# Two-layer graph network over 16 graphs with adjacency keep masks

A Trainium2 kernel in raw Bass, and a series of changes to it. Each change is traced through the code, then its result is given.

The kernel handles 16 graphs of 1024 nodes in scopes run one after another, among them `setup`, `layer0`, `changed`, three passes of layer 1 and `final`. In `layer0` all engines walk one plan that interleaves the layer's arithmetic with a dilation which writes a keep mask per graph, and `dilate_all` runs only if `changed` finds unsettled rows. The layer 1 passes stream each graph through rotating SBUF slots: sp loads and stores, pe does matmuls and transposes into PSUM, and act and dve normalise and evacuate. Within a scope counted semaphores order the engines, and a result read on the engine that wrote it is waited for as well. Most scopes take their semaphores from two banks of 76, and sp clears one bank while the other is in use.

## The inputs

The reference program's inputs, by name, type and shape:

~~~text
x: float32 [16, 1024, 128]
adj: float32 [16, 1024, 1024]
nodemask: int32 [16, 1024]
L0_gnn_W0: float32 [128, 128]
L0_gnn_b0: float32 [128]
L0_gnn_W1: float32 [128, 128]
L0_gnn_b1: float32 [128]
L0_gnn_W2: float32 [128, 128]
L0_gnn_b2: float32 [128]
L1_gnn_Wr1: float32 [128, 128]
L1_gnn_Wx1: float32 [128, 128]
L1_gnn_b1: float32 [128]
L1_gnn_g1: float32 [128]
L1_gnn_be1: float32 [128]
L1_gnn_Wr2: float32 [128, 128]
L1_gnn_Wx2: float32 [128, 128]
L1_gnn_b2: float32 [128]
L1_gnn_g2: float32 [128]
L1_gnn_be2: float32 [128]
L1_gnn_Wr3: float32 [128, 128]
L1_gnn_Wx3: float32 [128, 128]
L1_gnn_b3: float32 [128]
L1_gnn_g3: float32 [128]
L1_gnn_be3: float32 [128]
L1_gnn_Wl: float32 [384, 128]
L1_gnn_bl: float32 [128]
~~~

## The kernel

This version passes the check below. Parts that the changes do not touch are left out, as marked.

~~~python
from contextlib import ExitStack
import numpy as np
import concourse.bass as bass
from concourse import mybir
F32 = mybir.dt.float32
F32R = mybir.dt.float32r
F16 = mybir.dt.float16
BF16 = mybir.dt.bfloat16
FP8 = mybir.dt.float8e4
U8 = mybir.dt.uint8
I32 = mybir.dt.int32
ALU = mybir.AluOpType
ACT = mybir.ActivationFunctionType
AXX = mybir.AxisListType.X
G = 16
N = 1024
D = 128
NK = 8
BANK = 76
MAGIC = 8388608.0
ONE8 = 56.0
ROUNDS = [2, 3, 4, 6, 6, 3, 3, 8]
Q = 4
QUADS = G // Q
BLOCKS = QUADS * NK
PER_QUAD = sum(ROUNDS)
UNITS = [(2 * (u // 6) + u % 2, u % 6 // 2) for u in range(3 * G)]
ORDER = [G - 2, G - 1] + list(range(G - 2))
def bc(ap, n):
    return ap.unsqueeze(2).to_broadcast([ap.shape[0], ap.shape[1], n])
def blk(k):
    return slice(k * 128, k * 128 + 128)
def half(j):
    return slice(j * 512, j * 512 + 512)
def flat2(t):
    return t[:].rearrange("p k d -> p (k d)")
def over_rows(row):
    return row.unsqueeze(1).to_broadcast([128, NK, 128])
class Scope:
    def __init__(self, nc, ctx, name, bank=None):
        self.nc, self.ctx, self.name, self.bank, self.taken = nc, ctx, name, bank, 0
    def sb(self, name, shape, dt=F32):
        return self.ctx.enter_context(self.nc.sbuf_tensor(f"{self.name}_{name}", shape, dt))
    def ps(self, name, shape, dt=F32):
        return self.ctx.enter_context(self.nc.psum_tensor(f"{self.name}_{name}", shape, dt))
    def sems(self, names):
        names = names.split()
        if self.bank is None:
            return {n: self.ctx.enter_context(self.nc.semaphore(f"{self.name}_{n}")) for n in names}
        first, self.taken = self.taken, self.taken + len(names)
        assert self.taken <= len(self.bank)
        return dict(zip(names, self.bank[first:]))
def run(nc, pe=None, act=None, dve=None, pool=None, sp=None):
    with nc.Block() as block:
        if pe:
            block.tensor(pe)
        if act:
            block.scalar(act)
        if dve:
            block.vector(dve)
        if pool:
            block.gpsimd(pool)
        if sp:
            block.sync(sp)
def clear(e, bank):
    nums = [s.num for s in bank]
    e.sem_clear(range(nums[0], nums[-1] + 1))
def build(nc, A):
    with ExitStack() as top:
        def sb(name, shape, dt=F32):
            return top.enter_context(nc.sbuf_tensor(name, shape, dt))
        C = {}
        C["ident"] = sb("ident", [128, 128])
# ... lines 74 to 82 left out
        C["flags"] = sb("flags", [128, 128])
        C["flag"] = sb("flag", [128, 1], I32)
        S = {}
        for n in ("x1", "z1", "z2", "ag1", "ag2"):
            S[n] = nc.dram_tensor(f"scr_{n}", [G, 128, N], F32, kind="Internal").ap()
        S["keep"] = nc.dram_tensor("scr_keep", [G, NK, 128, N], U8, kind="Internal").ap()
        C["bank"] = [[top.enter_context(nc.semaphore(f"bank{b}_{i}")) for i in range(BANK)] for b in range(2)]
        C["adj"] = [sb(f"adj{i}", [128, NK, N]) for i in range(2)]
        setup(nc, A, C)
        layer0(nc, A, C, S)
        unsettled = changed(nc, C)
        with nc.If(unsettled > 0):
            dilate_all(nc, A, C, S)
# ... lines 96 to 108 left out
        C["z3"] = [C["adj"][g // NK][:, g % NK, :] for g in range(G)]
        C["part"] = [C["adj"][2 + g // NK][:, g % NK, :] for g in range(G)]
        layer1_third(nc, A, C, S)
        final(nc, A, C, S)
def setup(nc, A, C):
    with ExitStack() as ctx:
        P = Scope(nc, ctx, "s", C["bank"][1])
        S = P.sems("mask ident low upper mine fills")
        mi = P.sb("mi", [128, 128], I32)
        t = P.sb("t", [128, 2, 128])
        def sp(e):
            e.dma_start(mi[:], A["mask"]).then_inc(S["mask"], 16)
            e.wait_ge(S["mask"], 16)
# ... lines 122 to 154 left out
def weights(nc, A, C):
    with ExitStack() as ctx:
        P = Scope(nc, ctx, "w")
        S = P.sems("loads")
        def sp(e):
            e.dma_start(C["W"][:], A["W"]).then_inc(S["loads"], 16)
            e.dma_start(C["rows"][:], A["rows"].partition_broadcast(128)).then_inc(S["loads"], 16)
            e.dma_start(C["cols"][:], A["cols"]).then_inc(S["loads"], 16)
            e.wait_ge(S["loads"], 48)
# ... lines 164 to 167 left out
def col8(t, g):
    return t[:, g * NK:g * NK + NK]
class DilationPlan:
    def __init__(self, out):
        self.out, self.pend, self.signs = out, [], []
        self.fills, self.filled, self.rows = [(k, i, h) for k in range(NK) for i in range(Q) for h in range(2)], 0, 0
        self.stages, todo = [], []
        def add(width, *step):
            self.stages.append((width, bool(todo) and todo.pop(0), len(self.stages) % 2, step))
        for r in range(2 * Q):
            add(1.0, "rowload")
        for r in range(3):
            add(1.0, "idle")
        for n in range(BLOCKS):
            if n + 1 < BLOCKS:
                todo.extend([True] * (2 * Q))
            K = ROUNDS[n % NK]
            for i in range(Q):
                add(1, "start", n, i)
            for r in range(K):
                add(0.9, "rule", n, r)
                add(0.9, "drop", n, r)
            add(0.5, "check", n)
            for i in range(Q):
                add(1.15, "wide", n, i)
            if n % NK == NK - 1:
                add(1.0, "settle")
                for m in range(Q * NK):
                    add(1, "mask", n // NK * Q * NK + m)
# ... lines 197 to 238 left out
def layer0_plan():
# ... lines 240 to 254 left out
    def flush():
        out.extend(late)
        late.clear()
# ... lines 258 to 295 left out
    return out
def round_of(n, r):
    return PER_QUAD * (n // NK) + sum(ROUNDS[:n % NK]) + r
def lows(n, i):
    return (Q * (NK - 1)) * (n // NK) + Q * (n % NK - 1) + i + 1
def ticks(n, r):
    return 9 * round_of(n, r) + n + (1 if r else 0)
def layer0(nc, A, C, S):
    with ExitStack() as ctx:
        P = Scope(nc, ctx, "a", C["bank"][0])
        E = P.sems("w xl xld xs tln relu ph hr sq cl nrm rn vn tnh nh nl cos ew agg ev tpost xadd "
                   "bst bag lnsd lnrs lnr " + " ".join(f"adj{i}{k}" for i in range(2) for k in range(NK)))
        T = P.sems("ats0 ats1 at af0 af1 af2 sign low au x ct ru vr sd v8 wd av b1 rw tr kp kps0 kps1")
        W, rows = P.sb("W", [128, 3, 128]), P.sb("rows", [128, 3, 128])
        adj = C["adj"]
        xt = P.sb("x", [128, NK, 128])
# ... lines 312 to 323 left out
        AT = [P.sb(f"AT{i}", [128, NK, N], FP8) for i in range(Q)]
        R = [P.sb(f"R{i}", [128, NK, N], FP8) for i in range(Q)]
# ... lines 326 to 329 left out
        X = [P.sb(f"X{i}", [128, 128], FP8) for i in range(Q)]
# ... lines 331 to 342 left out
        def rank(i):
            return Dp[:, i // 2, (i % 2) * 144:(i % 2) * 144 + 144]
        def fill_of(f):
            quad, r = divmod(f, 2 * Q * NK)
            k, r = divmod(r, 2 * Q)
            return quad, k, r // 2, r % 2
        def row_of(r):
            n, c = divmod(r, 2 * Q)
            return n, c // 2, c % 2
        def sp(e):
            clear(e, C["bank"][1])
            e.dma_start(W[:], A["W"][:, 0:3, :]).then_inc(E["w"], 16)
            e.dma_start(rows[:], A["rows"][0:3, :].partition_broadcast(128)).then_inc(E["w"], 16)
            for kind, *a in plan:
                if kind == "adjload":
                    g, k = a
                    if g > 1:
                        e.wait_ge(E["ew"], 16 * (6 * (g // 2 - 1) + 4 + g % 2) + 2 * k + 2)
                    e.dma_start(adj[g % 2][:, k, :], A["adjT"][g, blk(k), :]).then_inc(E[f"adj{g % 2}{k}"], 16)
                elif kind == "lnload":
                    g, = a
                    if g:
                        e.wait_ge(E["tnh"], 6 * (g // 2) + g % 2)
                    e.dma_start(flat2(tmp), A["x"][g]).then_inc(E["xl"], 16)
                elif kind == "xfirst":
                    e.dma_start(flat2(xt), A["x"][a[0]]).then_inc(E["xld"], 16)
                elif kind == "xload":
                    g, = a
                    if g == 0:
                        e.wait_ge(E["lnr"], 2)
                    else:
                        e.wait_ge(E["xs"], 16 * g)
                    e.dma_start(flat2(xt), A["x"][g]).then_inc(E["xld"], 16)
                elif kind == "postb":
                    g = UNITS[a[0]][0]
                    e.wait_ge(E["xadd"], g + 1)
                    e.dma_start(S["x1"][g], flat2(xt)).then_inc(E["xs"], 16)
                elif kind == "fill":
                    f, = a
                    quad, k, i, h = fill_of(f)
                    if f > 1:
                        e.wait_ge(T["at"], f - 1)
                    e.dma_start(ats[h][:], A["adjT"][quad * Q + i][half(h), blk(k)].rearrange(
                        "(q p) n -> p q n", p=128)).then_inc(T[f"ats{h}"], 16)
                elif kind == "row":
                    r, = a
                    n, i, j = row_of(r)
                    if r > 2:
                        e.wait_ge(T["sign"], r - 2)
                    e.dma_start(af[r % 3][:], A["adj"][n // NK * Q + i, blk(n % NK), half(j)]).then_inc(
                        T[f"af{r % 3}"], 16)
                elif kind == "mask":
                    m, = a
                    e.wait_ge(T["kp"], 2 * m + 2)
                    e.dma_start(S["keep"][m // NK, m % NK], kp[m % 2][:].bitcast(U8)).then_inc(T[f"kps{m % 2}"], 16)
            e.wait_ge(E["xs"], 16 * G)
            e.wait_ge(T["kps0"], 16 * G * NK // 2)
            e.wait_ge(T["kps1"], 16 * G * NK // 2)
        def pool(e):
            for kind, *a in plan:
                if kind == "fill":
                    f, = a
                    quad, k, i, h = fill_of(f)
                    e.wait_ge(T[f"ats{h}"], 16 * (f // 2 + 1))
                    if quad:
                        e.wait_ge(T["wd"], 8 * (8 * (quad - 1) + k) + 2 * i + 2)
                    e.tensor_scalar(AT[i][:, 4 * h:4 * h + 4, blk(k)].bitcast(U8), ats[h][:], 0.0, ONE8,
                                    ALU.is_gt, ALU.mult).then_inc(T["at"], 1)
        def pe(e):
# ... lines 412 to 415 left out
            def count(i, src):
                e.matmul(rank(i)[:, 0:129], src, C["U2"][:, 0:129], start=True, stop=True).then_inc(T["ct"], 1)
            for kind, *a in plan:
                if kind == "lnc":
                    g, = a
                    e.wait_ge(E["lnr"], g + 1)
                    if g == 1:
                        e.wait_ge(E["nl"], 1)
# ... lines 424 to 519 left out
        def act(e):
            for kind, *a in plan:
# ... lines 522 to 531 left out
                elif kind == "hb":
                    u, = a
                    H = Hr[u % 2]
# ... lines 535 to 585 left out
        def dve(e):
# ... lines 587 to 589 left out
            for kind, *a in plan:
                if kind == "lna":
# ... lines 592 to 597 left out
                    if g:
                        e.wait_ge(E["bag"], NK * g)
                        e.wait_ge(E["lnr"], g)
                    for k in range(NK):
                        e.bn_stats(lnst[:, k, :], x[:, k, :]).then_inc(E["bst"], 1)
                    for k in range(NK):
                        e.wait_ge(E["bst"], NK * g + k + 1)
                        e.bn_aggr(lnmv[:, k, :], lnst[:, k, :]).then_inc(E["bag"], 1)
                elif kind == "lnb":
                    g, = a
# ... lines 608 to 613 left out
                    for k in range(NK):
                        t = e.tensor_scalar(tmp[:, k, :], x[:, k, :], lnmv[:, k, 0:1], lnrs[:, k:k + 1],
                                            ALU.subtract, ALU.mult)
                    t.then_inc(E["lnr"], 1)
                elif kind == "hb":
                    u, = a
# ... lines 620 to 622 left out
                    if u > 1:
                        e.wait_ge(E["agg"], 16 * (u - 2) + 16)
                    e.tensor_tensor(Hr[u % 2][:], pp[:], over_rows(rows[:, UNITS[u][1], :]), ALU.add).then_inc(E["hr"], 1)
                elif kind == "hc":
                    u, = a
                    e.wait_ge(E["sq"], u + 1)
                    if u:
                        e.wait_ge(E["nrm"], u)
                    e.tensor_scalar(s2[:], ss[:], 1e-24, None, ALU.max).then_inc(E["cl"], 1)
                elif kind == "hd":
                    u, = a
                    e.wait_ge(E["nrm"], u + 1)
                    if u:
                        e.wait_ge(E["vn"], u)
# ... lines 637 to 642 left out
                    e.tensor_tensor(nl[u % 2][:], flat2(pp), nh[u % 2][:].bitcast(F32), ALU.subtract).then_inc(E["nl"], 1)
                elif kind == "cos":
                    idx, = a
                    u, k, j = idx // 16, idx % 16 // 2, idx % 2
                    g, i = UNITS[u]
                    e.wait_ge(E["cos"], idx + 1)
                    if idx > 2:
                        e.wait_ge(E["agg"], idx - 2)
                    if i == 0 and j == 0:
                        e.wait_ge(E[f"adj{g % 2}{k}"], 16 * (g // 2 + 1))
                    e.tensor_tensor(ew[idx % 3][:], adj[g % 2][:, k, half(j)], cos[j][:], ALU.mult).then_inc(E["ew"], 1)
                elif kind == "postb":
                    g = UNITS[a[0]][0]
                    e.wait_ge(E["tpost"], g + 1)
                    e.wait_ge(E["xld"], 16 * (g + 2))
                    e.tensor_tensor(xt[:], pp[:], xt[:], ALU.add).then_inc(E["xadd"], 1)
                elif kind == "start":
                    n, i = a
                    quad, k = divmod(n, NK)
                    ab = Ab[Q * (n % 2) + i]
                    e.wait_ge(T["at"], 64 * quad + 8 * k + 2 * i + 2)
                    if k:
                        e.wait_ge(T["rw"], 8 * (n - 1) + 2 * i + 2)
                        e.tensor_tensor(AT[i][:, 0:k, blk(k)], AT[i][:, 0:k, blk(k)], R[i][:, 0:k, blk(k)],
                                        ALU.is_gt, saturate=False).then_inc(T["low"], 1)
                    e.wait_ge(T["sign"], 8 * n + 2 * i + 2)
                    if n or i:
                        e.wait_ge(T["x"], Q * n + i)
                    e.scalar_tensor_tensor(Au[:], ab[:, blk(k)], 0.0, C["tri"][:], ALU.max, ALU.mult,
                                           saturate=False).then_inc(T["au"], 1)
                    e.wait_ge(T["au"], Q * n + i + 1)
                    if n:
                        e.wait_ge(T["sd"], Q * (round_of(n, 0) - 1) + i + 1)
                    e.scalar_tensor_tensor(X[i][:], AT[i][:, k, blk(k)], 2.0, Au[:], ALU.mult, ALU.subtract,
                                           saturate=False).then_inc(T["x"], 1)
                elif kind == "rule":
                    n, r = a
                    t0, g0, k = ticks(n, r), n // NK * Q, n % NK
                    mv = mv4[:, g0:g0 + Q, k]
                    e.wait_ge(T["ct"], Q * (round_of(n, r) + 1))
                    if r == 0:
                        if n:
                            e.wait_ge(T["rw"], 8 * n)
                        e.tensor_copy(base[:], Dv[:, :, :, 132:134]).then_inc(T["ru"], 1)
                        t0 += 1
# ... lines 688 to 724 left out
                elif kind == "row_out":
# ... lines 726 to 730 left out
                    e.scalar_tensor_tensor(R[i][:, k, half(j)], v[c % 3][:], sm["sf"][:, i:i + 1],
                                           Ab[Q * (n % 2) + i][:, half(j)], ALU.not_equal, ALU.is_lt,
                                           saturate=False).then_inc(T["rw"], 1)
                elif kind == "mask":
                    m, = a
# ... lines 736 to 743 left out
def changed(nc, C):
    with ExitStack() as ctx:
        P = Scope(nc, ctx, "n")
        S = P.sems("sums total")
# ... lines 748 to 754 left out
            e.wait_ge(S["total"], 1)
            e.tensor_copy(C["flag"][:], ps[:])
        run(nc, pe=pe, dve=dve)
    return nc.values_load(C["flag"][0:1, 0:1], min_val=0, max_val=128 * 128 * 128)
def dilate_all(nc, A, C, S):
    with ExitStack() as ctx:
        P = Scope(nc, ctx, "g", C["bank"][1])
        E = P.sems("load at sign low x rank rule vr sd wd av b1 row tr kp")
        mi, mf, mv = P.sb("mi", [128, NK], I32), P.sb("mf", [128, NK]), P.sb("mv", [128, NK])
        AT, R = P.sb("AT", [128, NK, N], FP8), P.sb("R", [128, NK, N], FP8)
        ats, af = P.sb("ats", [128, NK, 128]), P.sb("af", [128, N])
        Ab, Au, X = P.sb("Ab", [128, N], FP8), P.sb("Au", [128, 128], FP8), P.sb("X", [128, 128], FP8)
        Sd, kp = P.sb("Sd", [128, 128], FP8), P.sb("kp", [128, N], FP8)
# ... lines 768 to 770 left out
        Dp = P.ps("D", [128, 2, 512])
        def stage(pe=None, act=None, dve=None, pool=None, sp=None):
            run(nc, pe, act, dve, pool, sp)
            for s in E.values():
# ... lines 775 to 801 left out
        with nc.Fori(0, G) as g:
            def graph(t):
                return t[bass.ds(g, 1)]
            def prepare(k):
                def sp(e):
                    if k == 0:
                        e.dma_start(mi[:], A["mask"][:, bass.ds(g * NK, NK)]).then_inc(E["load"], 16)
                    e.dma_start(ats[:], graph(A["adjT"]).rearrange("o n m -> (o n) m")[:, blk(k)].rearrange(
                        "(q p) n -> p q n", p=128)).then_inc(E["load"], 16)
                    e.dma_start(af[:], graph(A["adj"]).rearrange("o n m -> (o n) m")[blk(k), :]).then_inc(E["load"], 16)
                    e.wait_ge(E["load"], 48 if k == 0 else 32)
                def pool(e):
                    e.wait_ge(E["load"], 48 if k == 0 else 32)
                    e.tensor_scalar(AT[:, :, blk(k)].bitcast(U8), ats[:], 0.0, ONE8, ALU.is_gt,
                                    ALU.mult).then_inc(E["at"], 1)
                def act(e):
                    e.wait_ge(E["load"], 48 if k == 0 else 32)
                    e.activation(Ab[:], af[:], ACT.Sign, saturate=False).then_inc(E["sign"], 1)
                def dve(e):
# ... lines 821 to 856 left out
                def pe(e):
                    recount(e)
# ... lines 859 to 900 left out
                def sp(e):
                    e.wait_ge(E["kp"], 2)
                    e.dma_start(graph(S["keep"])[:, q].rearrange("o p n -> (o p) n"),
                                kp[:].bitcast(U8)).then_inc(E["load"], 16)
                    e.wait_ge(E["load"], 16)
# ... lines 906 to 914 left out
def adj_rows(A, g):
    return A["adjT"][g].rearrange("(k p) n -> p k n", p=128)
def fold(P, C, stats, l):
    E = P.sems("f_ag f_sd f_rs f_s f_ms f_t f_tb f_pv")
# ... lines 919 to 928 left out
    def dve(e, stats_done, count):
# ... lines 930 to 939 left out
        if l < 3:
            e.wait_ge(E["f_t"], 1)
            e.tensor_scalar(tb[:], C["onesf"][:], t, None, ALU.mult).then_inc(E["f_tb"], 1)
            e.wait_ge(E["f_pv"], 1)
            e.tensor_copy(C["rows"][:, 6, :], pv[:])
            e.tensor_scalar(C["W"][:, w, :], C["W"][:, w, :], s, None, ALU.mult)
    return pe, act, dve
def layer1_first(nc, A, C, S):
    with ExitStack() as ctx:
        P = Scope(nc, ctx, "b", C["bank"][1])
        E = P.sems("x0 x1 kp0 kp1 " + " ".join(f"adj{s}{c}" for s in range(3) for c in range(4))
                   + " bst bag lnsd lnrs lnr hr mk ds ag ev th hT tz zt bs zst0 zst1 a1st dgp dgm dgr dgc"
                   " pr1 pr2 c f sq cl nrm rn rm zr")
        adj = C["adj"]
        kp = [P.sb(f"kp{i}", [128, NK, N], FP8) for i in range(2)]
        x = [P.sb(f"x{i}", [128, NK, 128]) for i in range(2)]
# ... lines 956 to 970 left out
        def use_h(n):
            return 2 * n - 1 if n else 0
        def use_z(n):
            return 2 * n + 2 if n < G - 1 else 2 * G - 1
        def sp(e):
            def load(n):
                if n > 1:
                    e.wait_ge(E["hr"], n - 1)
                e.dma_start(flat2(x[n % 2]), S["x1"][ORDER[n]]).then_inc(E[f"x{n % 2}"], 16)
                if n > 1:
                    e.wait_ge(E["mk"], 8 * (n - 1))
                e.dma_start(kp[n % 2][:].bitcast(U8), S["keep"][ORDER[n]].rearrange("k p n -> p k n")).then_inc(
                    E[f"kp{n % 2}"], 16)
                if n > 2:
                    e.wait_ge(E["ag"], 2 * use_z(n - 3) + 2)
                    e.wait_ge(E["ds"], 7 * (n - 2))
                if n > 1:
                    for c in range(4):
                        e.dma_start(adj[n % 3][:, 2 * c:2 * c + 2, :],
                                    adj_rows(A, ORDER[n])[:, 2 * c:2 * c + 2, :]).then_inc(E[f"adj{n % 3}{c}"], 16)
            load(0)
            load(1)
            clear(e, C["bank"][0])
            load(2)
            for n in range(1, G + 1):
                m = n - 1
                e.wait_ge(E["zt"], m + 1)
                e.dma_start(S["z1"][ORDER[m]], zT[m % 2][:]).then_inc(E[f"zst{m % 2}"], 16)
                e.wait_ge(E["ev"], 2 * use_z(m) + 2)
                e.dma_start(S["ag1"][ORDER[m]], a1[:]).then_inc(E["a1st"], 16)
                if n + 2 < G:
                    load(n + 2)
            e.wait_ge(E["zst0"], 16 * G // 2)
            e.wait_ge(E["zst1"], 16 * G // 2)
            e.wait_ge(E["a1st"], 16 * G)
        def pe(e):
            def agg(n, src, use):
                for j in range(2):
                    if use:
# ... lines 1010 to 1016 left out
            for n in range(G + 1):
# ... lines 1018 to 1025 left out
                if n:
                    m = n - 1
                    e.wait_ge(E["zr"], m + 1)
                    e.wait_ge(E["c"], m + 1)
                    for k in range(NK):
# ... lines 1031 to 1051 left out
        def act(e):
            def ln(n):
                e.wait_ge(E["bag"], NK * (n + 1))
                e.activation(lnsd[:], lnmv[:, :, 1], ACT.Sqrt, bias=C["eps"][:, 0:1]).then_inc(E["lnsd"], 1)
                e.wait_ge(E["lnr"], n + 1)
                if n > 1:
                    e.wait_ge(E["th"], n - 1)
                e.activation(h[n % 2][:], x[n % 2][:], ACT.Relu).then_inc(E["hr"], 1)
            ln(0)
            for n in range(G + 1):
# ... lines 1062 to 1080 left out
                    if m:
                        e.wait_ge(E["a1st"], 16 * m)
                    for j in range(2):
                        e.wait_ge(E["ag"], 2 * use_z(m) + j + 1)
                        e.activation(a1[:, half(j)], acc[j][:], ACT.Copy).then_inc(E["ev"], 1)
                if n < G:
                    if n:
                        e.wait_ge(E["cl"], n)
                    if n > 1:
                        e.wait_ge(E["ag"], 2 * use_z(n - 2) + 2)
                    for k in range(NK):
                        e.wait_ge(E["f"], 8 * n + k + 1)
                        t = e.activation(z[n % 2][:, k, :], o[n % 2][:, k, :], ACT.Square, accum_out=ss[:, k:k + 1])
                    t.then_inc(E["sq"], 1)
                    e.wait_ge(E["cl"], n + 1)
                    e.activation(s3[:], s2[:], ACT.Sqrt).then_inc(E["nrm"], 1)
                    e.wait_ge(E["rm"], n + 1)
                    for k in range(NK):
                        t = e.activation(z[n % 2][:, k, :], o[n % 2][:, k, :], ACT.Relu, scale=rm[:, k:k + 1])
                    t.then_inc(E["zr"], 1)
            fold_act(e)
        def dve(e):
            def prep(n):
                xb, b, c = x[n % 2], adj[n % 3], kp[n % 2]
                e.wait_ge(E[f"x{n % 2}"], 16 * (n // 2 + 1))
                if n:
                    e.wait_ge(E["bag"], NK * n)
                    e.wait_ge(E["lnr"], n)
                for k in range(NK):
                    e.bn_stats(lnst[:, k, :], xb[:, k, :]).then_inc(E["bst"], 1)
                for k in range(NK):
                    e.wait_ge(E["bst"], NK * n + k + 1)
                    e.bn_aggr(lnmv[:, k, :], lnst[:, k, :]).then_inc(E["bag"], 1)
                e.wait_ge(E["lnsd"], n + 1)
                e.reciprocal(lnrs[:], lnsd[:]).then_inc(E["lnrs"], 1)
                e.wait_ge(E["lnrs"], n + 1)
                for k in range(NK):
                    t = e.tensor_scalar(xb[:, k, :], xb[:, k, :], lnmv[:, k, 0:1], lnrs[:, k:k + 1],
                                        ALU.subtract, ALU.mult)
                t.then_inc(E["lnr"], 1)
                e.wait_ge(E[f"kp{n % 2}"], 16 * (n // 2 + 1))
                for q in range(NK):
                    if n > 1 and q % 2 == 0:
                        e.wait_ge(E[f"adj{n % 3}{q // 2}"], 16 * (n // 3 + (1 if n % 3 == 2 else 0)))
                    e.tensor_tensor(b[:, q, :], b[:, q, :], c[:, q, :], ALU.mult).then_inc(E["mk"], 1)
            prep(0)
            for n in range(G + 1):
# ... lines 1128 to 1134 left out
                if n < G:
                    g = ORDER[n]
                    e.wait_ge(E["dgp"], n + 1)
                    if n:
                        e.wait_ge(E["dgc"], n)
                    e.tensor_scalar(dg[:], dp[:], 1.0, None, ALU.max).then_inc(E["dgm"], 1)
                    e.wait_ge(E["dgm"], n + 1)
                    e.reciprocal(C["rdeg"][:, g, :], dg[:]).then_inc(E["dgr"], 1)
# ... lines 1143 to 1145 left out
                    if n > 1:
                        e.wait_ge(E["zr"], n - 1)
                    e.tensor_tensor(o[n % 2][:], p2[:], over_rows(C["rows"][:, 3, :]), ALU.add).then_inc(E["c"], 1)
                    e.wait_ge(E["pr1"], n + 1)
                    e.wait_ge(E["c"], n + 1)
                    for k in range(NK):
                        e.scalar_tensor_tensor(o[n % 2][:, k, :], p1[:, k, :], C["rdeg"][:, g, k:k + 1],
                                               o[n % 2][:, k, :], ALU.mult, ALU.add).then_inc(E["f"], 1)
                    e.wait_ge(E["sq"], n + 1)
                    if n:
                        e.wait_ge(E["nrm"], n)
                    e.tensor_scalar(s2[:], ss[:], 1e-24, None, ALU.max).then_inc(E["cl"], 1)
                    e.wait_ge(E["nrm"], n + 1)
                    if n:
                        e.wait_ge(E["rm"], n)
                    e.reciprocal(rn[:], s3[:]).then_inc(E["rn"], 1)
                    e.wait_ge(E["rn"], n + 1)
                    if n:
                        e.wait_ge(E["zr"], n)
                    e.tensor_tensor(rm[:], rn[:], col8(C["mf"], g), ALU.mult).then_inc(E["rm"], 1)
            fold_dve(e, E["bs"], 2 * G)
        def pool(e):
            for n in range(G):
                b, d = adj[n % 3], dsum[n % 2]
                if n > 1:
                    e.wait_ge(E["dgp"], n - 1)
                e.wait_ge(E["mk"], 8 * n + 2)
                e.tensor_tensor(d[:], b[:, 0, :], b[:, 1, :], ALU.add).then_inc(E["ds"], 1)
                for q in range(2, NK):
                    e.wait_ge(E["mk"], 8 * n + q + 1)
                    e.wait_ge(E["ds"], 7 * n + q - 1)
                    e.tensor_tensor(d[:], d[:], b[:, q, :], ALU.add).then_inc(E["ds"], 1)
        run(nc, pe, act, dve, pool, sp)
def layer1_second(nc, A, C, S):
    with ExitStack() as ctx:
        P = Scope(nc, ctx, "c2", C["bank"][0])
        E = P.sems("zi0 zi1 zi2 ai0 ai1 ai2 kp0 kp1 kp2 " + " ".join(f"adj{s}{c}" for s in range(3) for c in range(4))
                   + " na mkd mkp ag ev tz zt bs zst0 zst1 a2st0 a2st1 pr1 pr2 c f f2 sq cl nrm rn rm zr")
        adj = C["adj"]
        kp = [P.sb(f"kp{i}", [128, NK, N], FP8) for i in range(3)]
        o = [P.sb(f"o{i}", [128, NK, 128]) for i in range(2)]
        z = [P.sb(f"z{i}", [128, NK, 128]) for i in range(2)]
# ... lines 1188 to 1196 left out
        HALF = NK // 2
        def slot(p):
            return (G - 1 - p) % 3
        def graph(p):
            return ORDER[G - 1 - p]
        def sp(e):
            def load(p):
                s, g = slot(p), graph(p)
                if p > 2:
                    e.wait_ge(E["pr2"], p - 2)
                e.dma_start(zi[s][:], S["z1"][g]).then_inc(E[f"zi{s}"], 16)
                if p > 2:
                    e.wait_ge(E["pr1"], p - 2)
                e.dma_start(ai[s][:], S["ag1"][g]).then_inc(E[f"ai{s}"], 16)
                if p > 2:
                    if p > 5:
                        e.wait_ge(E["mkd"], HALF * (p - 5))
                        e.wait_ge(E["mkp"], HALF * (p - 5))
                    e.dma_start(kp[s][:].bitcast(U8), S["keep"][g].rearrange("k p n -> p k n")).then_inc(E[f"kp{s}"], 16)
                    e.wait_ge(E["ag"], 2 * (p - 2))
                    for c in range(4):
                        e.dma_start(adj[s][:, 2 * c:2 * c + 2, :], adj_rows(A, g)[:, 2 * c:2 * c + 2, :]).then_inc(
                            E[f"adj{s}{c}"], 16)
            load(0)
            load(1)
            clear(e, C["bank"][1])
            for p in range(G + 1):
                if p:
                    m = p - 1
                    e.wait_ge(E["zt"], m + 1)
                    e.dma_start(S["z2"][graph(m)], zT[m % 2][:]).then_inc(E[f"zst{m % 2}"], 16)
                    e.wait_ge(E["ev"], 2 * m + 2)
                    e.dma_start(S["ag2"][graph(m)], a2[m % 2][:]).then_inc(E[f"a2st{m % 2}"], 16)
                if p + 2 < G:
                    load(p + 2)
            for i in range(2):
                e.wait_ge(E[f"zst{i}"], 16 * G // 2)
                e.wait_ge(E[f"a2st{i}"], 16 * G // 2)
        def pe(e):
            for p in range(G + 1):
                m = p - 1
                if p:
                    e.wait_ge(E["zr"], m + 1)
                    e.wait_ge(E["c"], m + 1)
                    for k in range(NK):
# ... lines 1242 to 1269 left out
        def act(e):
# ... lines 1271 to 1275 left out
            for p in range(G + 1):
                m = p - 1
                if p:
                    e.wait_ge(E["tz"], m + 1)
                    if m > 1:
                        e.wait_ge(E["bs"], 2 * (m - 1))
                        e.wait_ge(E[f"zst{m % 2}"], 16 * (m // 2))
                    e.activation(zT[m % 2][:], flat2(p2), ACT.Copy).then_inc(E["zt"], 1)
                if p < G:
                    if p:
                        e.wait_ge(E["cl"], p)
                    if p > 1:
                        e.wait_ge(E["ag"], 2 * (p - 1))
                    for k in range(NK):
                        e.wait_ge(E["f2"], 8 * p + k + 1)
                        t = e.activation(z[p % 2][:, k, :], o[p % 2][:, k, :], ACT.Square, accum_out=ss[:, k:k + 1])
                    t.then_inc(E["sq"], 1)
                    e.wait_ge(E["cl"], p + 1)
                    e.activation(s3[:], s2[:], ACT.Sqrt).then_inc(E["nrm"], 1)
                    e.wait_ge(E["rm"], p + 1)
                    for k in range(NK):
                        t = e.activation(z[p % 2][:, k, :], o[p % 2][:, k, :], ACT.Relu, scale=rm[:, k:k + 1])
                    t.then_inc(E["zr"], 1)
                for j in range(2):
                    if p:
# ... lines 1301 to 1308 left out
        def dve(e):
            for p in range(G + 1):
# ... lines 1311 to 1315 left out
                if p < G:
                    g, ob = graph(p), o[p % 2]
                    e.wait_ge(E["pr2"], p + 1)
                    if p > 1:
                        e.wait_ge(E["zr"], p - 1)
                    e.tensor_tensor(ob[:], p2[:], over_rows(C["rows"][:, 4, :]), ALU.add).then_inc(E["c"], 1)
                    e.wait_ge(E["pr1"], p + 1)
# ... lines 1323 to 1331 left out
                    if p:
                        e.wait_ge(E["nrm"], p)
                    e.tensor_scalar(s2[:], ss[:], 1e-24, None, ALU.max).then_inc(E["cl"], 1)
                    e.wait_ge(E["nrm"], p + 1)
                    if p:
                        e.wait_ge(E["rm"], p)
                    e.reciprocal(rn[:], s3[:]).then_inc(E["rn"], 1)
                    e.wait_ge(E["rn"], p + 1)
                    if p:
                        e.wait_ge(E["zr"], p)
                    e.tensor_tensor(rm[:], rn[:], col8(C["mf"], g), ALU.mult).then_inc(E["rm"], 1)
                    if p > 2:
                        s = slot(p)
# ... lines 1345 to 1350 left out
        def pool(e):
            for p in range(3, G):
                s = slot(p)
                e.wait_ge(E[f"kp{s}"], 16 * (p // 3))
                for q in range(HALF, NK):
                    if q % 2 == 0:
                        e.wait_ge(E[f"adj{s}{q // 2}"], 16 * (p // 3))
                    e.tensor_tensor(adj[s][:, q, :], adj[s][:, q, :], kp[s][:, q, :], ALU.mult).then_inc(E["mkp"], 1)
        run(nc, pe, act, dve, pool, sp)
def layer1_third(nc, A, C, S):
    with ExitStack() as ctx:
        P = Scope(nc, ctx, "c3", C["bank"][1])
        E = P.sems("zi0 zi1 zi2 ai0 ai1 ai2 yi0 yi1 xi0 xi1 nz ny tz zt bs pr1 pr2 py c f f2 sq cl nrm rn rm zr yy"
                   " pb px part")
        zT, part = C["z3"], [p.rearrange("p (k d) -> p k d", d=128) for p in C["part"]]
        o = [P.sb(f"o{i}", [128, NK, 128]) for i in range(2)]
        z = [P.sb(f"z{i}", [128, NK, 128]) for i in range(2)]
        yy = P.sb("yy", [128, NK, 128])
# ... lines 1369 to 1373 left out
        stats = P.sb("stats", [128, 2 * G, 6])
        p1, p2, py = (P.ps(n, [128, NK, 128]) for n in ("p1", "p2", "py"))
        fold_pe, fold_act, fold_dve = fold(P, C, stats, 3)
        def sp(e):
            for n in range(G):
                s, i = n % 3, n % 2
                if n == 2:
                    clear(e, C["bank"][0])
                if n > 2:
                    e.wait_ge(E["py"], n - 2)
                e.dma_start(zi[s][:], S["z2"][n]).then_inc(E[f"zi{s}"], 16)
                e.dma_start(ai[s][:], S["ag2"][n]).then_inc(E[f"ai{s}"], 16)
                if n > 1:
                    e.wait_ge(E["py"], n - 1)
                e.dma_start(yi[i][:], S["z1"][n]).then_inc(E[f"yi{i}"], 16)
                if n > 1:
                    e.wait_ge(E["px"], n - 1)
                e.dma_start(flat2(xi[i]), S["x1"][n]).then_inc(E[f"xi{i}"], 16)
        def pe(e):
            def turn(m):
                e.wait_ge(E["zr"], m + 1)
                for k in range(NK):
                    t = e.transpose(p2[:, k, :], z[m % 2][:, k, :], C["ident"][:])
                t.then_inc(E["tz"], 1)
            for n in range(G):
                s = n % 3
                e.wait_ge(E["nz"], n + 1)
                if n == 1:
                    e.wait_ge(E["c"], 1)
                elif n > 1:
                    e.wait_ge(E["zt"], n - 1)
                for k in range(NK):
                    t = e.matmul(p2[:, k, :], zi[s][:, blk(k)], C["W"][:, 8, :], start=True, stop=True)
                t.then_inc(E["pr2"], 1)
                e.wait_ge(E[f"ai{s}"], 16 * (n // 3 + 1))
                if n:
# ... lines 1410 to 1427 left out
        def act(e):
# ... lines 1429 to 1431 left out
            for n in range(G):
                zb, ob = z[n % 2], o[n % 2]
                if n:
                    turn(n - 1)
                    e.wait_ge(E["cl"], n)
                for k in range(NK):
                    e.wait_ge(E["f2"], 8 * n + k + 1)
                    t = e.activation(zb[:, k, :], ob[:, k, :], ACT.Square, accum_out=ss[:, k:k + 1])
                t.then_inc(E["sq"], 1)
                e.wait_ge(E["cl"], n + 1)
                e.activation(s3[:], s2[:], ACT.Sqrt).then_inc(E["nrm"], 1)
                e.wait_ge(E["rm"], n + 1)
                for k in range(NK):
                    t = e.activation(zb[:, k, :], ob[:, k, :], ACT.Relu, scale=rm[:, k:k + 1])
                t.then_inc(E["zr"], 1)
                e.wait_ge(E["py"], n + 1)
                if n:
# ... lines 1449 to 1454 left out
        def dve(e):
# ... lines 1456 to 1459 left out
            for n in range(G):
                ob = o[n % 2]
                e.wait_ge(E["pr2"], n + 1)
                if n > 1:
                    e.wait_ge(E["zr"], n - 1)
                e.tensor_tensor(ob[:], p2[:], over_rows(C["rows"][:, 5, :]), ALU.add).then_inc(E["c"], 1)
                e.wait_ge(E["pr1"], n + 1)
# ... lines 1467 to 1477 left out
                if n:
                    e.wait_ge(E["nrm"], n)
                e.tensor_scalar(s2[:], ss[:], 1e-24, None, ALU.max).then_inc(E["cl"], 1)
                e.wait_ge(E["nrm"], n + 1)
                if n:
                    e.wait_ge(E["rm"], n)
                e.reciprocal(rn[:], s3[:]).then_inc(E["rn"], 1)
                e.wait_ge(E["rn"], n + 1)
                if n:
                    e.wait_ge(E["zr"], n)
                e.tensor_tensor(rm[:], rn[:], col8(C["mf"], n), ALU.mult).then_inc(E["rm"], 1)
            moments(G - 1)
            fold_dve(e, E["bs"], 2 * G)
# ... lines 1491 to 1507 left out
                e.wait_ge(E["px"], n + 1)
                e.wait_ge(E["yy"], n + 1)
                e.tensor_tensor(part[n], part[n], yy[:], ALU.add).then_inc(E["part"], 1)
        run(nc, pe, act, dve, pool, sp)
def final(nc, A, C, S):
    with ExitStack() as ctx:
        P = Scope(nc, ctx, "f", C["bank"][0])
        E = P.sems("h p add out")
        pp = [P.ps(f"p{i}", [128, NK, 128]) for i in range(4)]
        def sp(e):
            for g in range(G):
                e.wait_ge(E["add"], g + 1)
                e.dma_start(A["out"][g], C["part"][g]).then_inc(E["out"], 16)
            e.wait_ge(E["out"], 16 * G)
        def pe(e):
            for g in range(G):
                e.wait_ge(E["h"], g + 1)
                if g > 3:
                    e.wait_ge(E["add"], g - 3)
                for k in range(NK):
                    t = e.matmul(pp[g % 4][:, k, :], C["z3"][g][:, blk(k)], C["W"][:, 11, :], start=True, stop=True)
                t.then_inc(E["p"], 1)
        def act(e):
            for g in range(G):
                e.activation(C["z3"][g], C["z3"][g], ACT.Identity, bias=C["t"][:, 2:3],
                             scale=C["s"][:, 2:3]).then_inc(E["h"], 1)
        def dve(e):
            for g in range(G):
                e.wait_ge(E["p"], g + 1)
                for k in range(NK):
                    t = e.scalar_tensor_tensor(C["part"][g][:, blk(k)], pp[g % 4][:, k, :],
                                               C["mf2"][:, g * NK + k:g * NK + k + 1], C["part"][g][:, blk(k)],
                                               ALU.mult, ALU.add)
                t.then_inc(E["add"], 1)
        run(nc, pe=pe, act=act, dve=dve, sp=sp)
def kernel(**inputs):
    import concourse.bacc as bacc
    from concourse.bass_utils import run_bass_kernel_spmd as run
    I = {k: np.asarray(v) for k, v in inputs.items()}
# ... lines 1547 to 1554 left out
    W = [I["L0_gnn_W0"], I["L0_gnn_W1"], I["L0_gnn_W2"], I["L1_gnn_Wr1"], I["L1_gnn_Wx1"], I["L1_gnn_Wr2"],
# ... lines 1556 to 1565 left out
    for name, a in arrays.items():
        feed[f"in_{name}"] = a
        args[name] = nc.dram_tensor(f"in_{name}", a.shape, mybir.dt.from_np(a.dtype), kind="ExternalInput").ap()
    args["out"] = nc.dram_tensor("out_0", (G, 128, N), F32, kind="ExternalOutput").ap()
# ... lines 1570 to 1574 left out
~~~

## The check

Each version is built for the chip and then run in the instruction-level simulator with its race detector on. The run must end, and the outputs must be finite and agree with the reference within bounds. A version can fail by a data race (a PSUM bank conflict among them), a semaphore race, a deadlock, NaN or inf, wrong values, a read of memory that it has not written, or a refusal by the build. The simulator fills memory that was never written with NaN and refuses most reads of bytes that still belong to an earlier tile.

## Change 1, to the kernel above

~~~diff
--- before.py
+++ after.py
@@ -1152,16 +1152,12 @@
                         e.scalar_tensor_tensor(o[n % 2][:, k, :], p1[:, k, :], C["rdeg"][:, g, k:k + 1],
                                                o[n % 2][:, k, :], ALU.mult, ALU.add).then_inc(E["f"], 1)
                     e.wait_ge(E["sq"], n + 1)
-                    if n:
-                        e.wait_ge(E["nrm"], n)
                     e.tensor_scalar(s2[:], ss[:], 1e-24, None, ALU.max).then_inc(E["cl"], 1)
                     e.wait_ge(E["nrm"], n + 1)
                     if n:
-                        e.wait_ge(E["rm"], n)
+                        e.wait_ge(E["zr"], n)
                     e.reciprocal(rn[:], s3[:]).then_inc(E["rn"], 1)
                     e.wait_ge(E["rn"], n + 1)
-                    if n:
-                        e.wait_ge(E["zr"], n)
                     e.tensor_tensor(rm[:], rn[:], col8(C["mf"], g), ALU.mult).then_inc(E["rm"], 1)
             fold_dve(e, E["bs"], 2 * G)
         def pool(e):
@@ -1282,8 +1278,6 @@
                         e.wait_ge(E[f"zst{m % 2}"], 16 * (m // 2))
                     e.activation(zT[m % 2][:], flat2(p2), ACT.Copy).then_inc(E["zt"], 1)
                 if p < G:
-                    if p:
-                        e.wait_ge(E["cl"], p)
                     if p > 1:
                         e.wait_ge(E["ag"], 2 * (p - 1))
                     for k in range(NK):
~~~

In layer1_first's dve, the change drops the nrm wait before s2 and puts the zr wait, in place of rm's, before the reciprocal; layer1_second's act loses its cl wait before Square. Two things are to be checked: whether dve's last read of ss in layer1_second is ordered before act rewrites it, and whether zr at n implies that rn's previous reader in layer1_first has finished.

In layer1_second, act's Square pass at p writes ss through `accum_out=ss[:, k:k + 1]`. Dve's `e.tensor_scalar(s2[:], ss[:], 1e-24, None, ALU.max)` reads ss, and its read for p - 1 posts cl number p. On trip p - 1 act passed `e.wait_ge(E["cl"], p + 1)`, which there asks for p, in front of its Sqrt. The Square pass at p stands behind that wait in act's own stream, so ss is read before it is rewritten.

In layer1_first, rn is read by `e.tensor_tensor(rm[:], rn[:], col8(C["mf"], g), ALU.mult)`, which posts rm number n on trip n - 1. Act waits for rm at n before that trip's Relu pass, whose last Relu posts zr number n. Hence zr at n implies that rn has been read, and the wait still precedes the write of rm. It cannot block: dve already holds sq at n + 1, which act issues behind those Relus.

The reader of s2 is act's Sqrt. Dve waited for nrm at n before the reciprocal of trip n - 1, so s2 is free.

Verdict: it passes the check.

Result: the version passed the check.

## Change 2, to the kernel above

~~~diff
--- before.py
+++ after.py
@@ -16,7 +16,6 @@
 N = 1024
 D = 128
 NK = 8
-BANK = 76
 MAGIC = 8388608.0
 ONE8 = 56.0
 ROUNDS = [2, 3, 4, 6, 6, 3, 3, 8]
@@ -37,19 +36,14 @@
 def over_rows(row):
     return row.unsqueeze(1).to_broadcast([128, NK, 128])
 class Scope:
-    def __init__(self, nc, ctx, name, bank=None):
-        self.nc, self.ctx, self.name, self.bank, self.taken = nc, ctx, name, bank, 0
+    def __init__(self, nc, ctx, name):
+        self.nc, self.ctx, self.name = nc, ctx, name
     def sb(self, name, shape, dt=F32):
         return self.ctx.enter_context(self.nc.sbuf_tensor(f"{self.name}_{name}", shape, dt))
     def ps(self, name, shape, dt=F32):
         return self.ctx.enter_context(self.nc.psum_tensor(f"{self.name}_{name}", shape, dt))
     def sems(self, names):
-        names = names.split()
-        if self.bank is None:
-            return {n: self.ctx.enter_context(self.nc.semaphore(f"{self.name}_{n}")) for n in names}
-        first, self.taken = self.taken, self.taken + len(names)
-        assert self.taken <= len(self.bank)
-        return dict(zip(names, self.bank[first:]))
+        return {n: self.ctx.enter_context(self.nc.semaphore(f"{self.name}_{n}")) for n in names.split()}
 def run(nc, pe=None, act=None, dve=None, pool=None, sp=None):
     with nc.Block() as block:
         if pe:
@@ -62,9 +56,6 @@
             block.gpsimd(pool)
         if sp:
             block.sync(sp)
-def clear(e, bank):
-    nums = [s.num for s in bank]
-    e.sem_clear(range(nums[0], nums[-1] + 1))
 def build(nc, A):
     with ExitStack() as top:
         def sb(name, shape, dt=F32):
@@ -86,7 +77,6 @@
         for n in ("x1", "z1", "z2", "ag1", "ag2"):
             S[n] = nc.dram_tensor(f"scr_{n}", [G, 128, N], F32, kind="Internal").ap()
         S["keep"] = nc.dram_tensor("scr_keep", [G, NK, 128, N], U8, kind="Internal").ap()
-        C["bank"] = [[top.enter_context(nc.semaphore(f"bank{b}_{i}")) for i in range(BANK)] for b in range(2)]
         C["adj"] = [sb(f"adj{i}", [128, NK, N]) for i in range(2)]
         setup(nc, A, C)
         layer0(nc, A, C, S)
@@ -112,7 +102,7 @@
         final(nc, A, C, S)
 def setup(nc, A, C):
     with ExitStack() as ctx:
-        P = Scope(nc, ctx, "s", C["bank"][1])
+        P = Scope(nc, ctx, "s")
         S = P.sems("mask ident low upper mine fills")
         mi = P.sb("mi", [128, 128], I32)
         t = P.sb("t", [128, 2, 128])
@@ -299,10 +289,10 @@
 def lows(n, i):
     return (Q * (NK - 1)) * (n // NK) + Q * (n % NK - 1) + i + 1
 def ticks(n, r):
-    return 9 * round_of(n, r) + n + (1 if r else 0)
+    return 9 * round_of(n, r) + n
 def layer0(nc, A, C, S):
     with ExitStack() as ctx:
-        P = Scope(nc, ctx, "a", C["bank"][0])
+        P = Scope(nc, ctx, "a")
         E = P.sems("w xl xld xs tln relu ph hr sq cl nrm rn vn tnh nh nl cos ew agg ev tpost xadd "
                    "bst bag lnsd lnrs lnr " + " ".join(f"adj{i}{k}" for i in range(2) for k in range(NK)))
         T = P.sems("ats0 ats1 at af0 af1 af2 sign low au x ct ru vr sd v8 wd av b1 rw tr kp kps0 kps1")
@@ -350,7 +340,6 @@
             n, c = divmod(r, 2 * Q)
             return n, c // 2, c % 2
         def sp(e):
-            clear(e, C["bank"][1])
             e.dma_start(W[:], A["W"][:, 0:3, :]).then_inc(E["w"], 16)
             e.dma_start(rows[:], A["rows"][0:3, :].partition_broadcast(128)).then_inc(E["w"], 16)
             for kind, *a in plan:
@@ -758,7 +747,7 @@
     return nc.values_load(C["flag"][0:1, 0:1], min_val=0, max_val=128 * 128 * 128)
 def dilate_all(nc, A, C, S):
     with ExitStack() as ctx:
-        P = Scope(nc, ctx, "g", C["bank"][1])
+        P = Scope(nc, ctx, "g")
         E = P.sems("load at sign low x rank rule vr sd wd av b1 row tr kp")
         mi, mf, mv = P.sb("mi", [128, NK], I32), P.sb("mf", [128, NK]), P.sb("mv", [128, NK])
         AT, R = P.sb("AT", [128, NK, N], FP8), P.sb("R", [128, NK, N], FP8)
@@ -946,7 +935,7 @@
     return pe, act, dve
 def layer1_first(nc, A, C, S):
     with ExitStack() as ctx:
-        P = Scope(nc, ctx, "b", C["bank"][1])
+        P = Scope(nc, ctx, "b")
         E = P.sems("x0 x1 kp0 kp1 " + " ".join(f"adj{s}{c}" for s in range(3) for c in range(4))
                    + " bst bag lnsd lnrs lnr hr mk ds ag ev th hT tz zt bs zst0 zst1 a1st dgp dgm dgr dgc"
                    " pr1 pr2 c f sq cl nrm rn rm zr")
@@ -990,7 +979,6 @@
                                     adj_rows(A, ORDER[n])[:, 2 * c:2 * c + 2, :]).then_inc(E[f"adj{n % 3}{c}"], 16)
             load(0)
             load(1)
-            clear(e, C["bank"][0])
             load(2)
             for n in range(1, G + 1):
                 m = n - 1
@@ -1178,7 +1166,7 @@
         run(nc, pe, act, dve, pool, sp)
 def layer1_second(nc, A, C, S):
     with ExitStack() as ctx:
-        P = Scope(nc, ctx, "c2", C["bank"][0])
+        P = Scope(nc, ctx, "c2")
         E = P.sems("zi0 zi1 zi2 ai0 ai1 ai2 kp0 kp1 kp2 " + " ".join(f"adj{s}{c}" for s in range(3) for c in range(4))
                    + " na mkd mkp ag ev tz zt bs zst0 zst1 a2st0 a2st1 pr1 pr2 c f f2 sq cl nrm rn rm zr")
         adj = C["adj"]
@@ -1219,7 +1207,6 @@
                             E[f"adj{s}{c}"], 16)
             load(0)
             load(1)
-            clear(e, C["bank"][1])
             for p in range(G + 1):
                 if p:
                     m = p - 1
@@ -1359,7 +1346,7 @@
         run(nc, pe, act, dve, pool, sp)
 def layer1_third(nc, A, C, S):
     with ExitStack() as ctx:
-        P = Scope(nc, ctx, "c3", C["bank"][1])
+        P = Scope(nc, ctx, "c3")
         E = P.sems("zi0 zi1 zi2 ai0 ai1 ai2 yi0 yi1 xi0 xi1 nz ny tz zt bs pr1 pr2 py c f f2 sq cl nrm rn rm zr yy"
                    " pb px part")
         zT, part = C["z3"], [p.rearrange("p (k d) -> p k d", d=128) for p in C["part"]]
@@ -1377,8 +1364,6 @@
         def sp(e):
             for n in range(G):
                 s, i = n % 3, n % 2
-                if n == 2:
-                    clear(e, C["bank"][0])
                 if n > 2:
                     e.wait_ge(E["py"], n - 2)
                 e.dma_start(zi[s][:], S["z2"][n]).then_inc(E[f"zi{s}"], 16)
@@ -1398,9 +1383,7 @@
             for n in range(G):
                 s = n % 3
                 e.wait_ge(E["nz"], n + 1)
-                if n == 1:
-                    e.wait_ge(E["c"], 1)
-                elif n > 1:
+                if n > 1:
                     e.wait_ge(E["zt"], n - 1)
                 for k in range(NK):
                     t = e.matmul(p2[:, k, :], zi[s][:, blk(k)], C["W"][:, 8, :], start=True, stop=True)
@@ -1511,7 +1494,7 @@
         run(nc, pe, act, dve, pool, sp)
 def final(nc, A, C, S):
     with ExitStack() as ctx:
-        P = Scope(nc, ctx, "f", C["bank"][0])
+        P = Scope(nc, ctx, "f")
         E = P.sems("h p add out")
         pp = [P.ps(f"p{i}", [128, NK, 128]) for i in range(4)]
         def sp(e):
~~~

The change gives each scope its own semaphores instead of cleared banks, removes the r-dependent term from ticks, and drops layer1_third's c wait at n == 1. Two things are to be checked: whether ticks(n, r) counts every earlier ru increment, the base copy's included, for r above 0, and whether dve's read of p2 for graph 0 precedes pe's matmuls into p2 at n == 1.

`ROUNDS[0]` is 2, so block 0 has rounds (0, 0) and (0, 1). In "rule" the copy into base runs only at r == 0, ends in `.then_inc(T["ru"], 1)` and is followed by `t0 += 1`. The new ticks(1, 0) is 9 * 2 + 1 = 19: two rounds of nine increments and one copy. Before round (0, 1), ru has therefore received one copy and nine, which is 10, yet ticks(0, 1) is 9 * 1 + 0 = 9.

The first increment of round (0, 1) brings ru to 11, while t0 + 1 is 10, a count that round (0, 0) has already supplied. A wait counted from t0 passes with its producer still in flight. The Trainium skill's VectorE page states that the pipeline flush does not make a same-engine read after write safe, so the reader of the round's first result races with its writer.

In layer1_third, dve's read of p2 for graph 0 posts c, and pe's wait for it before the n == 1 matmuls is gone. The lines printed do not show whether another wait covers it, but build calls layer0 first, so the ru race is met first.

Verdict: it fails with a data race.

Result: the version failed with a data race.

~~~text
RaceCondition: Single-core race (core 0)
READ(a_cnt) without proper synchronization with prior op WRITE(a_cnt) which is DVE instruction #135, but this READ is only synchronized with DVE instructions through #133.
Prior Instruction I-15553 : DVE TensorTensor wait:S[a_ct]>=8 out=[dt.float32@a_cnt_set:[[4, 128], [1, 4]]] in=[dt.float32@a_D_set+128:[[1024, 128], [512, 2], [144, 2]], dt.float32@a_base_set+1:[[8, 128], [2, 4]]] op=AluOpType.add  update:S[a_ru]++1
Current Instruction I-15555 : DVE TensorScalarPtr wait:S[a_ru]>=10 out=[dt.float32@a_sm_t_set:[[4, 128], [1, 4]]] in=[dt.float32@a_cnt_set:[[4, 128], [1, 4]], 0.5, 0.5] op0=AluOpType.add reverse0=False op1=AluOpType.mult reverse1=False apply_transpose=False is_tensor_scalar_addr=False is_scalar_tensor_tensor=False is_tensor_tensor_scan=False negate_second_output=False  update:S[a_ru]++1
~~~

## Change 3, to the kernel above

~~~diff
--- before.py
+++ after.py
@@ -1084,8 +1084,6 @@
                         e.wait_ge(E["ag"], 2 * use_z(m) + j + 1)
                         e.activation(a1[:, half(j)], acc[j][:], ACT.Copy).then_inc(E["ev"], 1)
                 if n < G:
-                    if n:
-                        e.wait_ge(E["cl"], n)
                     if n > 1:
                         e.wait_ge(E["ag"], 2 * use_z(n - 2) + 2)
                     for k in range(NK):
@@ -1103,9 +1101,6 @@
             def prep(n):
                 xb, b, c = x[n % 2], adj[n % 3], kp[n % 2]
                 e.wait_ge(E[f"x{n % 2}"], 16 * (n // 2 + 1))
-                if n:
-                    e.wait_ge(E["bag"], NK * n)
-                    e.wait_ge(E["lnr"], n)
                 for k in range(NK):
                     e.bn_stats(lnst[:, k, :], xb[:, k, :]).then_inc(E["bst"], 1)
                 for k in range(NK):
~~~

In layer1_first, the change removes act's cl wait before the Square pass that writes ss, and the bag and lnr waits that opened dve's prep. Two things are to be checked: whether the tensor_scalar reads of lnmv for one graph are ordered before bn_aggr rewrites lnmv for the next, and whether act's remaining waits order dve's read of ss before Square overwrites it.

For the graph of prep(n - 1), lnmv is read by act's Sqrt and by dve's eight tensor_scalar, through `lnmv[:, k, 0:1]`. The Sqrt posts lnsd number n, and dve waited for it before that graph's reciprocal. In prep(n) eight bn_stats follow those tensor_scalar in dve's stream, and each bn_aggr waits on `e.wait_ge(E["bst"], NK * n + k + 1)`, a count posted by a bn_stats of prep(n). The Trainium skill's PSUM page calls VectorE's queue strict FIFO, so a finished bn_stats has the earlier tensor_scalar through the pipe in front of it. Both reads of lnmv precede its rewrite.

The stats tile lnst is read by bn_aggr, which brings bag to 8 * n in prep(n - 1). Act's Sqrt waits for that count before it posts lnsd number n, so dve's wait on lnsd covers the next bn_stats. The next reciprocal rewrites lnrs behind lnsd number n + 1, which act posts after bag reaches 8 * (n + 1), so the earlier tensor_scalar have read lnrs by then.

Act's Square pass at n rewrites ss, which dve's `e.tensor_scalar(s2[:], ss[:], 1e-24, None, ALU.max)` read on trip n - 1, posting cl number n. Act passed `e.wait_ge(E["cl"], n + 1)` on trip n - 1, asking for n there, before its Sqrt. The Square pass comes later in the same stream, so ss is free.

Verdict: it passes the check.

Result: the version passed the check.
